# A change to a kernel

A Trainium2 kernel in raw Bass. Each change is traced through the code before it is run; then its result is given, and at the end why.

## The inputs

From the reference program:

~~~python
kernel_name = 'mk_flamingo_gated_d1_seqx_r8_492b33'
~~~

The reference program's inputs, by name, type and shape:

~~~text
x: float32 [16, 100, 128]
ctx_768: float32 [16, 1444, 96]
g_xattn: float32 [1]
g_ffn: float32 [1]
L0_xattn_w_q: float32 [128, 1024]
L0_xattn_w_k: float32 [96, 1024]
L0_xattn_w_v: float32 [96, 1024]
L0_xattn_w_o: float32 [1024, 128]
L0_xattn_b_o: float32 [128]
L0_ffn_norm1_w: float32 [128]
L0_ffn_norm2_w: float32 [128]
L0_ffn_wq: float32 [128, 128]
L0_ffn_wk: float32 [128, 128]
L0_ffn_wv: float32 [128, 128]
L0_ffn_wo: float32 [128, 128]
L0_ffn_router_w: float32 [128, 8]
L0_ffn_sh_gate: float32 [128, 256]
L0_ffn_sh_up: float32 [128, 256]
L0_ffn_sh_down: float32 [256, 128]
L0_ffn_e_gate: float32 [8, 128, 256]
L0_ffn_e_up: float32 [8, 128, 256]
L0_ffn_e_down: float32 [8, 256, 128]
~~~

## The kernel

This version passes the check below. Parts that the changes do not touch are left out, as marked.

~~~python
from contextlib import ExitStack
from math import log
import concourse.bass as bass
from concourse import mybir
F32 = mybir.dt.float32
F16 = mybir.dt.float16
ALU = mybir.AluOpType
ACT = mybir.ActivationFunctionType
AX = mybir.AxisListType
LN_EPS = 1e-5
RMS_EPS = 1e-6
P = 128
def flamingo_kernel(nc, x, ctx, g_xattn, g_ffn, w_q, w_k, w_v, w_o, b_o, norm1_w, norm2_w,
                    wq, wk, wv, wo, router_w, sh_gate, sh_up, sh_down, e_gate, e_up, e_down, out):
    B, S, D = x.shape
    KV, C = ctx.shape[1:]
    DH = 64
    H = w_q.shape[1] // DH
    DS = D // H
    E, _, F = e_gate.shape
# ... lines 21 to 25 left out
    GW = 4 * S
    ROWS = H * S
    UNITS = 2 * CH
    RT = -(-ROWS // P)
    MW = 512
    MP = -(-KV // MW)
    SHIFT = 10 * log(2.0) * DH ** 0.5
    YB = [(0, 1, 2), (3, 4, 5), (6, 7)]
    YW = D + 1
    EU = (E + 1) * NF
    plan = {i: [] for i in range(UNITS)}
# ... lines 37 to 53 left out
    F_LOAD = {0: .3, 1: 2.1, 6: 0, 7: 0, 8: 0, 9: 0, 10: .6, 11: .3, 12: .3, 13: .3}
    LOAD = {"t": .7, "q": .6, "y0": 0.55, "y1": 0.55, "ln": .5, "xf": .4, "rs": .5, "h2": .2}
    load = {i: sum(F_LOAD.get(u[1], 1.1) if u[0] == "f" else LOAD[u[0]] for u in plan[i]) for i in plan}
# ... lines 57 to 64 left out
    for i in share:
        for _ in range(share[i]):
            plan[i].append(("p", n))
            n += 1
    plan[21].append(("m", 0))
    ROUTER = ["max", "sub", "sum", "inv", "prob", "best0", "tie0", "rank0", "first0", "pick0", "drop",
              "best1", "tie1", "rank1", "first1", "pick1", "gap", "norm", "weight0", "weight1",
              "weigh0", "weigh1", "add", "shared"]
    RT_CUTS = [0, 2, 5, 7, 9, 11, 13, 15, 17, 19, 22, 24]
    RT_UNITS = len(RT_CUTS) - 1
    RT_EXPS = {0: "sub", 7: "gap"}
# ... lines 76 to 81 stand in the diff
    for n, unit in enumerate([("y1", 0), ("y1", 1), ("y1", 2), ("ln", 0), ("xf", 0)] + [("f", n) for n in range(13)] +
                             [("rs", 0), ("h2", 0), ("f", 13), ("r", 1)]):
        LAST.append(unit)
        at_most = {'y1': 1, 'ln': 4, 'xf': 0, 'rs': 2, 'h2': 0, 'r': 99, ('f', 2): 0, ('f', 3): 0, ('f', 4): 0, ('f', 5): 0, ('f', 10): 2}.get(unit if unit[0] == "f" else unit[0], 1)
        for _ in range(at_most):
# ... lines 87 to 96 stand in the diff
    A_LAST = sum(u[0] in KINDS_LAST for u in flat)
    AT_FIRST = len(PREP)
    AT_LOOP = AT_FIRST + A_FIRST
    END = AT_LOOP + A * (B - 2) + A_LAST
    TOTAL = END + sum(u[0] not in NO_BANK for u in LAST)
# ... lines 102 to 116 left out
    def aux_base(b, kind):
        fixed = {"prep": (0, 0), "first": (AT_FIRST, AT_FIRST), "end": (END, END - 4 * (B - 2) - 4)}
        return fixed.get(kind) or ((b - 1) * A + AT_LOOP, (b - 1) * (A - 4) + AT_LOOP)
    ODD = {"prep": 0, "first": AT_FIRST % 2, "odd": AT_LOOP % 2, "even": (AT_LOOP + A) % 2,
           "last": (AT_LOOP + A * (B - 2)) % 2, "end": END % 2}
    def batch_of(unit, b):
        return b + {"t": 1, "q": 1, "p": 1, "m": 1, "y0": 0}.get(unit[0], -1)
    F_STEPS = ["stats", "aggr", "xf", "h", "qT", "v", "mx0", "mx1", "mx2", "mx3", "rc",
               "stats2", "aggr2", "h2"]
# ... lines 126 to 138 stand in the diff
    NW_PARTS = 6
    with ExitStack() as stack:
        def sb(name, shape, dt=F32):
            return stack.enter_context(nc.sbuf_tensor(name, shape, dt))
        def sem(name):
            return stack.enter_context(nc.semaphore(name))
        ident = sb("ident", [P, P])
        ident16 = sb("ident16", [P, P], F16)
        head_mask = sb("head_mask", [P, H])
        minus_half = sb("minus_half", [P, H])
        x1 = sb("x1", [S, B, D])
        x2 = sb("x2", [S, B, D])
        xlnT = sb("xlnT", [D, B * S])
        h2T = sb("h2T", [D, B * S])
        Mh = sb("Mh", [D, H, C])
        Nh = sb("Nh", [C + 1, H, YW])
# ... lines 155 to 172 left out
        n1 = sb("n1", [D, 1])
        n2 = sb("n2", [D, 1])
        sw = sb("sw", [D, 4, D])
# ... lines 176 to 180 left out
        xf = sb("xf", [S, D])
# ... lines 182 to 196 left out
        w_hi = [sb(f"{w}_hi", [P, E + 1, F], F16) for w in ("wg", "wu", "wd")]
        w_lo = [sb(f"{w}_lo", [P, E + 1, F], F16) for w in ("wg", "wu", "wd")]
        h_hi = sb("h_hi", [D, B * S], F16)
        h_lo = sb("h_lo", [D, B * S], F16)
        rw = sb("rw", [D, E])
        gx = sb("gx", [P, 1])
        gf = sb("gf", [P, 1])
        tx = sb("tx", [P, 1])
        tf = sb("tf", [P, 1])
# ... lines 206 to 222 stand in the diff
            return c * NPS + (P_STEPS.index(name) + 1)
        def pcol(name):
            k = P_STEPS.index(name)
            return ps[:, k:k + 1]
        def lo_made(b, i):
            if i < 0:
                return lo_made(b - 1, i + UNITS)
            by_pool = sum(u < i for u in LO_POOL)
# ... lines 231 to 233 left out
        def set_wait(eng, signal, order, name):
            eng.wait_ge(signal, order.index(name) + 1)
        def wait_apart(eng, signal, value):
            if not isinstance(value, int):
                value = eng.to_reg(value)
                eng.wait_ge(w_in, 16)
# ... lines 240 to 254 left out
        def run_aux(aux, units, b, kind, parity):
# ... lines 256 to 258 left out
            for u in units:
# ... lines 260 to 262 left out
                last = order[k - 2] if k >= 2 else None
# ... lines 264 to 268 left out
        def cut(q, n):
            return slice(q * n, q * n + n) if isinstance(q, int) else bass.ds(q * n, n)
        def tok(b):
            return slice(b * S, b * S + S) if isinstance(b, int) else bass.ds(b * S, S)
        def bat(b, n=1):
            return slice(b, b + n) if isinstance(b, int) else bass.ds(b, n)
        def kc(j):
            m = P if j < FULL else REM
            return slice(j * P, j * P + m), m
        def part_cols(part):
            return slice(PARTS[part][0] * S, PARTS[part][1] * S)
# ... lines 280 to 286 stand in the diff
            return t[:, :, :].rearrange("p e f -> p (e f)").bitcast(F32)[0:rows, 0:width]
        wk_nat = as_f32(w_hi[0], C, H * DH)
        wv_nat = as_f32(w_hi[1], C, H * DH)
        wo_nat = as_f32(w_hi[2], P, H // 2 * D).rearrange("p (a d) -> p a d", d=D)
        wqT = as_f32(w_lo[0], P, H // 2 * D).rearrange("p (a d) -> p a d", d=D)
        wkT = as_f32(w_lo[1], P, H // 2 * C).rearrange("p (a c) -> p a c", c=C)
        wvT = as_f32(w_lo[2], P, H // 2 * C).rearrange("p (a c) -> p a c", c=C)
        xc = x2
        lnsum = sb("lnsum", [S, B])
        lnvar = sb("lnvar", [S, B])
        lnr = sb("lnr", [S, B])
        bot = sb("bot", [S, D])
        sqb = sb("sqb", [S, B, D])
# ... lines 300 to 307 left out
        comb = xlnT[0:S, 3 * B * E:3 * B * E + B * (E + 1)].rearrange("p (b e) -> p b e", e=E + 1)
# ... lines 309 to 312 left out
        def probs_rest(eng, engine, b, i):
            m = kc(i % CH)[1]
            eng.wait_ge(probs_hi, b * UNITS + (i + 1))
            if not (isinstance(b, int) and b == 0 and i < 3):
# ... lines 317 to 322 stand in the diff
        def _(sp):
            def load(dst, src, signal=w_in):
                sp.dma_start(dst, src).then_inc(signal, 16)
            def load_ctx(b):
                sp.dma_start(ctx_nat[:, 0:FULL, :], ctx[bat(b), 0:FULL * P, :].rearrange(
                    "b (p j) c -> p (b j) c", j=FULL)).then_inc(ctx_in, 16)
                sp.dma_start(ctx_nat[0:REM, FULL, :], ctx[bat(b), FULL * P:KV, :].rearrange(
                    "b r c -> (b r) c")).then_inc(ctx_in, 16)
            def send_row(b, parity, free):
                sp.wait_ge(aux_free, free + 1)
# ... lines 333 to 347 stand in the diff
            load(n2[:, :], norm2_w.rearrange("(p a) -> p a", a=1), e_in)
            load(rw[:, :], router_w, e_in)
            for dst, many, one in ((wg, e_gate, sh_gate), (wu, e_up, sh_up)):
                load(dst[:, 0:E, :], many.rearrange("e d f -> d e f"), e_in)
                load(dst[:, E, :], one, e_in)
            for e in range(E):
                load(wd[:, e, :, :], e_down[e].rearrange("(a p) d -> p a d", p=P), e_in)
            load(wd[:, E, :, :], sh_down.rearrange("(a p) d -> p a d", p=P), e_in)
            def load_after(b):
                sp.wait_ge(hi_out, b * 7 + 3)
                sp.wait_ge(split, (b + 1) * len(CTX_PARTS))
                load_ctx(b + 1)
            def row_of(b, kind, parity):
                if kind != "first":
                    sp.wait_ge(scores, b * UNITS)
# ... lines 363 to 374 left out
            for q in range(4):
                sp.wait_ge(fin, q + 1)
                sp.dma_start(out[4 * q:4 * q + 4].rearrange("b s d -> s b d"),
                             sqb[:, 4 * q:4 * q + 4, :]).then_inc(out_done, 16)
            sp.wait_ge(out_done, 64)
        @block.gpsimd
        def _(pool):
            g = nc.gpsimd
            def step(name, ins):
                ins.then_inc(set_pool, 1)
                set_wait(pool, set_pool, SET_POOL, name)
            def select(t, base, pattern, cm, op, fill):
                return g.affine_select(out=t[:, :], in_=t[:, :], compare_op=op, fill=fill, base=base,
                                       pattern=pattern, channel_multiplier=cm)
            step("-1/2", g.memset(minus_half[:, :], -0.5))
            step("zero ident", g.memset(ident[:, :], 0.0))
# ... lines 391 to 398 stand in the diff
            for q in range(2):
                step(f"ones cT{q}", g.memset(cT_hi[q][C:C + 1, :], 1.0))
                step(f"pad c_hi{q}", g.memset(c_hi[q][:, :, C:P], 0.0))
                step(f"ones c_hi{q}", g.memset(c_hi[q][:, :, C:C + 1], 1.0))
                step(f"pad c_lo{q}", g.memset(c_lo[q][:, :, C:P], 0.0))
            step("mx", g.memset(mx[:, :, :], 0.0))
            step("ones v9", g.memset(v9[:, :, DS:DS + 1], 1.0))
            step("ones mask", g.memset(head_mask[:, :], 1.0))
            step("mask above", select(head_mask, 0, [[-DS, H]], 1, ALU.is_ge, 0.0))
            step("head_mask", select(head_mask, DS - 1, [[DS, H]], -1, ALU.is_ge, 0.0))
            def ctx_lo(b, parity):
                pool.wait_ge(ctx_hi, b + 1)
                for r, js in CTX_PARTS:
                    g.tensor_tensor(c_lo[parity][0:r, js, 0:C], ctx_nat[0:r, js, :],
                                    c_hi[parity][0:r, js, 0:C], ALU.subtract).then_inc(split, 1)
            def add_heads(b, half, n, free_of):
                done = b * 2 * HALF + half * HALF
                def add(n, to, x, y):
                    if n:
                        wait_apart(pool, y_add, done + n)
                    g.tensor_tensor(to, x, y, ALU.add).then_inc(y_add, 1)
                y = y_sb[:, (half * len(YB) + n) % 2, :, :]
                pool.wait_ge(aux_free, free_of((f"y{half}", n)))
# ... lines 422 to 427 left out
            def small(c, name, ins):
                ins.then_inc(pool_step, 1)
                wait_apart(pool, pool_step, p_at(c, name))
            half = minus_half[0:S, 0:1]
            def norm_1(c):
                var = aggr[:, 1:2]
                wait_apart(pool, f_step, f_at(c, "aggr"))
                small(c, "var+eps", g.tensor_scalar(pcol("var+eps"), var, LN_EPS, None, ALU.add))
                small(c, "rstd", g.tensor_tensor(pcol("rstd"), pcol("var+eps"), half, ALU.pow))
                small(c, "rstd2", g.tensor_tensor(pcol("rstd2"), pcol("rstd"), pcol("rstd"), ALU.mult))
                small(c, "ms", g.tensor_tensor(pcol("ms"), pcol("rstd2"), var, ALU.mult))
                small(c, "ms+eps", g.tensor_scalar(pcol("ms+eps"), pcol("ms"), RMS_EPS, None, ALU.add))
                small(c, "r", g.tensor_tensor(pcol("r"), pcol("ms+eps"), half, ALU.pow))
                small(c, "rr", g.tensor_tensor(pcol("rr"), pcol("r"), pcol("rstd"), ALU.mult))
            def norm_2(c):
                pool.wait_ge(f_step, f_at(c, "aggr2"))
                small(c, "mean2", g.tensor_tensor(pcol("mean2"), aggr2[:, 0:1], aggr2[:, 0:1], ALU.mult))
                small(c, "ms2", g.tensor_tensor(pcol("ms2"), pcol("mean2"), aggr2[:, 1:2], ALU.add))
                small(c, "ms2+eps", g.tensor_scalar(pcol("ms2+eps"), pcol("ms2"), RMS_EPS, None, ALU.add))
                small(c, "r2", g.tensor_tensor(pcol("r2"), pcol("ms2+eps"), half, ALU.pow))
            ctx_lo(0, 0)
            step("n1", g.tensor_scalar(sw[:, 0:3, :], sw[:, 0:3, :], n1[:, 0:1], None, ALU.mult))
            for e in range(E):
                step(f"rank of {e}", g.memset(rt_no[:, e:e + 1], float(E - e)))
            pool.wait_ge(e_in, 16 * E_LOADS)
            step("rw", g.tensor_scalar(rw[:, :], rw[:, :], n2[:, 0:1], None, ALU.mult))
            def inputs_lo(part):
                cols = part_cols(part)
                pool.wait_ge(h_hi_out, part + 1)
                g.tensor_tensor(h_lo[:, cols], h2T[:, cols], h_hi[:, cols], ALU.subtract).then_inc(h_lo_out, 1)
            def hidden_lo(q, n):
                pool.wait_ge(hid_hi_out, q * EU + (n + 1))
# ... lines 460 to 467 stand in the diff
                    return base + at[unit][1] + 1
                if kind != "first":
                    for n in range(len(YB)):
                        add_heads(b - 1, 1, n, free_of)
# ... lines 472 to 477 stand in the diff
                        inputs_lo(0)
                    if i in LO_POOL:
                        probs_rest(pool, g, b, i)
                if kind != "first":
# ... lines 482 to 485 left out
            for kind, n in LAST:
# ... lines 487 to 492 left out
                elif kind == "e" and 0 <= n - 2 < EU:
# ... lines 494 to 496 left out
                for n in range(EU):
                    hidden_lo(q, n)
            groups(pool, group)
        @block.tensor
# ... lines 501 to 541 stand in the diff
                cols, m = kc(j)
                if isinstance(b, int) and b == 0 and i < 2:
                    pass
                else:
                    pe.wait_ge(probs_hi, b * UNITS + (i - 1))
                if i == 0:
                    pe.wait_ge(row_in, (b + 1) * 32)
                s = i % 2
                outs = [psum[0:m, 2 * s + k, 0:GW] for k in range(2)]
# ... lines 551 to 557 left out
                t.then_inc(scores, 1)
            def pv_unit(b, parity, i, between=lambda: None):
# ... lines 560 to 562 left out
                if i == 0:
                    pe.wait_ge(split, (b + 1) * len(CTX_PARTS))
                if j == 0 and not (isinstance(b, int) and b == 0 and i == 0):
                    pe.wait_ge(acc_out, b * 2 + i // CH)
# ... lines 567 to 573 left out
                t.then_inc(pv, 1)
# ... lines 575 to 583 left out
            def down(q, n):
                e, f = divmod(n, NF)
                pe.wait_ge(hid_lo_out, q * EU + (n + 1))
                if f == 0 and e >= 2:
                    pe.wait_ge(sum2, q * 4 * (E + 1) + 4 * (e - 1))
                elif f == 0:
                    wait_past(pe, sum2, q * 4 * (E + 1))
# ... lines 591 to 596 left out
            def aux(seq, free, par, unit, b, parity, out_of, last):
                kind, n = unit
                if kind == "e":
                    if n == 0:
                        pe.wait_ge(w_split, 3 * NW_PARTS)
                        pe.wait_ge(h_lo_out, 1)
                        pe.wait_ge(probs_hi, B * UNITS)
                    if n < EU:
                        gate_up(0, n)
                    if n == LAG:
                        pe.wait_ge(acc_out, B * 2)
# ... lines 608 to 611 left out
                if not (isinstance(seq, int) and seq < 2):
                    pe.wait_ge(*last)
                bank = psum[:, AUXB + par, :]
                if kind == "t":
                    if n == 0:
                        pe.wait_ge(ctx_in, (b + 1) * 32)
# ... lines 618 to 624 left out
                elif kind == "p":
                    rt, part = divmod(n, MP)
                    if n == 0:
                        pe.wait_ge(aux_free, free)
                    r = rows_of(rt)
                    w = min(MW, KV - part * MW)
                    t = mm(bank[0:r, 0:w], qk_hi[parity][0:C, rt * P:rt * P + r],
                           cT_hi[parity][0:C, part * MW:part * MW + w], start=True, stop=True)
# ... lines 633 to 641 stand in the diff
                elif kind in ("y0", "y1"):
                    half = int(kind[1])
                    if n == 0:
                        pe.wait_ge(acc_out, b * 2 + (half + 1))
                    for k, h in enumerate(YB[n]):
                        t = mm(bank[0:S, k * YW:(k + 1) * YW], acc_sb[half][:, h // 4, (h % 4) * S:(h % 4 + 1) * S],
                               Nh[:, half * HALF + h, :], start=True, stop=True)
                elif n == 0:
                    pe.wait_ge(f_step, f_at(b, "h"))
                    t = tr(bank[:, 0:S], hn[:, :], ident[0:S, 0:S])
                elif n == 1:
                    pe.wait_ge(aux_free, out_of(("f", 0)))
# ... lines 654 to 656 left out
                elif n < 6:
                    if n == 2:
                        pe.wait_ge(aux_free, out_of(("f", 1)))
# ... lines 660 to 670 left out
                elif n == 11:
                    pe.wait_ge(aux_free, out_of(("f", 10)))
                    t = tr(bank[:, 0:S], sctx[:, :, :].rearrange("p h d -> p (h d)"), ident[0:S, 0:S])
                elif n == 12:
                    pe.wait_ge(aux_free, out_of(("f", 11)))
                    t = mm(bank[0:S, 0:D], sctxT[:, :], sw[:, 3, :], start=True, stop=True)
                else:
                    pe.wait_ge(f_step, f_at(b, "h2"))
                    t = tr(bank[:, 0:S], hn2[:, :], ident[0:S, 0:S])
                t.then_inc(aux_full, 1)
# ... lines 681 to 702 left out
                        gate_up(q, n)
                    if n >= LAG:
                        down(q, n - LAG)
            groups(pe, group, lambda: pe.wait_ge(h_lo_out, 2))
# ... lines 707 to 715 stand in the diff
                if kind == "t":
                    w = min(512, KV - 512 * n)
                    a(cT_hi[parity][0:C, 512 * n:512 * n + w], psum[0:C, AUXB + par, 0:w], ACT.Copy).then_inc(hi_out, 1)
                else:
                    a(qk_hi[parity][0:C, GW * n:GW * (n + 1)], psum[0:C, AUXB + par, 0:GW], ACT.Copy).then_inc(hi_out, 1)
            def ctx_hi_parts(b, kind, parity):
                act.wait_ge(ctx_in, (b + 1) * 32)
                if kind not in ("prep", "first"):
                    act.wait_ge(pv, (b - 1) * UNITS)
                for r, js in CTX_PARTS:
                    ins = a(c_hi[parity][0:r, js, 0:C], ctx_nat[0:r, js, :], ACT.Copy)
                ins.then_inc(ctx_hi, 1)
            def probs(b, i):
                m = kc(i % CH)[1]
                act.wait_ge(scores, b * UNITS + (i + 1))
                if not (isinstance(b, int) and b == 0 and i < 3):
                    act.wait_ge(*lo_made(b, i - 3))
                    act.wait_ge(pv, b * UNITS + (i - 2))
                src = psum[0:m, 2 * (i % 2):2 * (i % 2) + 2, 0:GW]
                a(p32[0:m, i % 3, :, :], src, ACT.Exp, scale=DH ** -0.5)
                a(p_hi[0:m, i % 3, :, :], src, ACT.Exp, scale=DH ** -0.5).then_inc(probs_hi, 1)
            def acc_evac(b, half):
                act.wait_ge(pv, b * UNITS + (half + 1) * CH)
                a(acc_sb[half][:, :, :], psum[0:C + 1, ACCB:ACCB + 2, 0:GW], ACT.Copy).then_inc(acc_out, 1)
            def self_exp(free, c, g):
                act.wait_ge(aux_free, free + 1)
                a(ex[:, g, :, :], ex[:, g, :, :], ACT.Exp, scale=DS ** -0.5).then_inc(exp_out, 1)
            def hidden_hi(q, n):
                act.wait_ge(hid, q * EU + (n + 1))
                wait_past(act, down_full, q * EU + max(n - (HS - 1), 0))
                a(hid_hi[:, n % HS, :], hidden[:, n % 3, :], ACT.Copy).then_inc(hid_hi_out, 1)
            def silu_unit(q, n):
                act.wait_ge(gu_full, q * EU + (n + 1))
                wait_past(act, hid, q * EU + max(n - 2, 0))
                a(silu[:, n % 3, :], psum[:, 2 * (n % 2), 0:GW], ACT.Silu).then_inc(silu_out, 1)
            def router_exp_step(part, n):
                if n in RT_EXPS:
                    act.wait_ge(top, part * len(ROUTER) + (ROUTER.index(RT_EXPS[n]) + 1))
                    bs = slice(*PARTS[part])
                    t = rt_p[:, bs, :] if RT_EXPS[n] == "sub" else rt_e[:, bs]
                    a(t, t, ACT.Exp).then_inc(router_exp, 1)
            def aux(seq, free, par, unit, b, parity, out_of, last):
# ... lines 758 to 761 left out
                elif unit[0] == "r":
                    cols = part_cols(unit[1])
                    act.wait_ge(aux_free, free)
                    a(h_hi[:, cols], h2T[:, cols], ACT.Copy).then_inc(h_hi_out, 1)
# ... lines 766 to 772 left out
                elif by_act(unit):
                    act.wait_ge(aux_full, seq + 1)
                    a(pT[:, unit[1] - 6, :], psum[0:S, AUXB + par, 0:GW], ACT.Copy).then_inc(pt_out, 1)
            set_wait(act, set_pool, SET_POOL, "pad c_lo1")
            ctx_hi_parts(0, "prep", 0)
            run_aux(aux, PREP, 0, "prep", 0)
            def body(b, kind, parity):
                for i in range(UNITS):
# ... lines 781 to 783 left out
                    if i == 2 and kind not in ("first", "last"):
                        act.wait_ge(scores, b * UNITS)
# ... lines 786 to 804 left out
        def _(dve):
            v = nc.vector
            tt, ts, stt, cp = v.tensor_tensor, v.tensor_scalar, v.scalar_tensor_tensor, v.tensor_copy
            def step(name, ins, wait=True):
# ... lines 809 to 854 stand in the diff
                w = (wg, wu, wd_flat)[k][:, es, :]
                hi, lo = w_hi[k][:, es, :], w_lo[k][:, es, :]
                done = k * NW_PARTS + n
                if n % 2 == 0:
                    ins = ts(hi, w, n2[:, 0:1], None, ALU.mult) if k < 2 else cp(hi, w)
                else:
                    dve.wait_ge(w_split, done)
                    ins = stt(lo, w, n2[:, 0:1], hi, ALU.mult, ALU.subtract) if k < 2 else \
                        tt(lo, w, hi, ALU.subtract)
                ins.then_inc(w_split, 1)
            def f_inc(ins, c, name, wait=False):
                ins.then_inc(f_step, 1)
                if wait:
                    wait_apart(dve, f_step, f_at(c, name))
            def router(part, unit):
                b0, b1 = PARTS[part]
                bs, nb = slice(b0, b1), b1 - b0
# ... lines 872 to 874 left out
                rank = rt_no[:, :].unsqueeze(1).broadcast_to([S, nb, E])
                for k in range(RT_CUTS[unit], RT_CUTS[unit + 1]):
                    name = ROUTER[k]
                    dve.wait_ge(top, part * len(ROUTER) + k) if part or k else None
                    if name in ("sum", "norm"):
                        dve.wait_ge(router_exp, 2 * part + (1 if name == "sum" else 2))
# ... lines 881 to 883 left out
                    ins = {
                        "max": lambda: v.tensor_reduce(most, p, AX.X, ALU.max),
                        "sub": lambda: tt(p, p, be(most), ALU.subtract),
                        "sum": lambda: v.tensor_reduce(most, p, AX.X, ALU.add),
# ... lines 888 to 892 left out
                        "first": lambda: v.tensor_reduce(most, pick, AX.X, ALU.max),
# ... lines 894 to 903 left out
                    ins = ins.get(name) or ins[name[:-1]]
                    ins().then_inc(top, 1)
            def hidden_unit(q, n):
                dve.wait_ge(silu_out, q * EU + (n + 1))
                wait_past(dve, hid_lo_out, q * EU + max(n - 2, 0))
                tt(hidden[:, n % 3, :], silu[:, n % 3, :], psum[:, 2 * (n % 2) + 1, 0:GW], ALU.mult).then_inc(hid, 1)
            def add_expert(q, e):
                dve.wait_ge(down_full, q * EU + NF * (e + 1))
                if e:
                    dve.wait_ge(sum2, q * 4 * (E + 1) + 4 * e)
                for k in range(4):
                    xb = x2[:, bat(q * 4 + k), :].squeeze(1)
                    w = comb[:, bat(q * 4 + k), e]
                    stt(xb, psum[0:S, ACCB + e % 2, k * D:(k + 1) * D], w, xb, ALU.mult, ALU.add).then_inc(sum2, 1)
            def result(q):
                dve.wait_ge(sum2, (q + 1) * 4 * (E + 1))
                four = cut(q, 4)
                stt(sqb[:, four, :], x2[:, four, :], tf[0:S, 0:1], x1[:, four, :], ALU.mult, ALU.add).then_inc(fin, 1)
            def aux(seq, free, par, unit, b, parity, out_of, last):
                kind, n = unit
                bank = psum[:, AUXB + par, :]
# ... lines 925 to 929 left out
                if kind == "xf":
                    dve.wait_ge(pool_step, p_at(b, "rr"))
# ... lines 932 to 936 left out
                if kind == "rs":
                    wait_apart(dve, aux_free, free)
# ... lines 939 to 941 left out
                if kind == "h2":
                    dve.wait_ge(pool_step, p_at(b, "r2"))
                    f_inc(ts(hn2[:, :], x2[:, bat(b), :].squeeze(1), pcol("r2"), None, ALU.mult), b, "h2")
                    return
                if kind in ("t", "q"):
                    dve.wait_ge(hi_out, b * 7 + (n + 1 + 3 * (kind == "q")))
                    if kind == "t":
                        cols = slice(512 * n, min(KV, 512 * (n + 1)))
                        hi, lo = cT_hi[parity][0:C, cols], cT_lo[parity][:, cols]
                        w = cols.stop - cols.start
                    else:
                        w = GW
                        hi, lo = (t[parity][0:C, GW * n:GW * (n + 1)] for t in (qk_hi, qk_lo))
                    tt(lo, bank[0:C, 0:w], hi, ALU.subtract).then_inc(aux_free, 1)
                    return
# ... lines 957 to 962 stand in the diff
                    if n >= 5 and n % 2 == 1:
                        add_expert(0, (n - 5) // 2)
                    if n == EU + 3:
                        result(0)
                    return
# ... lines 968 to 973 stand in the diff
                    dve.wait_ge(aux_free, free + 1)
                    return
                if kind == "p":
                    rt, part = divmod(n, MP)
                    w = min(MW, KV - part * MW)
                    r = rows_of(rt)
                    v.tensor_reduce(mx[0:r, rt, part:part + 1], bank[0:r, 0:w], AX.X, ALU.max)\
                        .then_inc(aux_free, 1)
                    if n == NPU - 1:
                        dve.wait_ge(aux_free, free + 1)
                        v.tensor_reduce(mx_row[:, :], mx[:, :, :], AX.X, ALU.max).then_inc(max_step, 1)
                        dve.wait_ge(max_step, b * 2 + 1)
                        ts(mneg[:, :], mx_row[:, :], -1.0, SHIFT, ALU.mult, ALU.add).then_inc(max_step, 1)
                elif kind == "m":
                    if not (isinstance(b, int) and b == 0):
                        dve.wait_ge(row_in, b * 32)
                    cp(mrow[:, :], bank[0:RT, 0:P // 2].bitcast(F16)).then_inc(aux_free, 1)
                elif kind in ("y0", "y1"):
                    half = int(kind[1])
                    nh = len(YB[n])
                    heads = bank[0:S, 0:nh * YW].rearrange("p (k w) -> p k w", w=YW)
                    at = half * len(YB) + n
                    dve.wait_ge(aux_free, free)
                    v.reciprocal(y_rc[:, 0:nh], heads[:, :, D]).then_inc(y_rcp, 1)
                    if not (isinstance(b, int) and b == 0 and at < 2):
                        dve.wait_ge(y_add, b * 2 * HALF + (Y_READ[at - 2] - 2 * HALF * (at < 2)))
                    dve.wait_ge(y_rcp, b * 2 * len(YB) + (at + 1))
                    tt(y_sb[:, at % 2, 0:nh, :], heads[:, :, 0:D],
                       y_rc[:, 0:nh].unsqueeze(2).broadcast_to([S, nh, D]), ALU.mult).then_inc(aux_free, 1)
                elif n == 0:
                    cp(hT[:, :], bank[:, 0:S]).then_inc(aux_free, 1)
                elif n == 1:
                    f_inc(cp(qT[:, :], bank[:, 0:S]), b, "qT")
                    f_inc(cp(v9[:, :, 0:DS], bank[0:S, 2 * P:3 * P].rearrange("p (h d) -> p h d", d=DS)), b, "v")
                    tt(kbd[:, :, :], bank[:, P:P + S].unsqueeze(1).broadcast_to([P, H, S]),
                       head_mask[:, :].unsqueeze(2).broadcast_to([P, H, S]), ALU.mult).then_inc(aux_free, 1)
                elif n < 6:
# ... lines 1011 to 1013 left out
                    tt(ex[:, g, :, :], sc, mx4[:, g, :].unsqueeze(2).broadcast_to([S, 4, S]),
                       ALU.subtract).then_inc(aux_free, 1)
                elif n == 10:
                    o9 = bank[0:S, 0:H * (DS + 1)].rearrange("p (h d) -> p h d", d=DS + 1)
                    f_inc(v.reciprocal(s_rc[:, :], o9[:, :, DS]), b, "rc", True)
                    tt(sctx[:, :, :], o9[:, :, 0:DS], s_rc[:, :].unsqueeze(2).broadcast_to([S, H, DS]),
                       ALU.mult).then_inc(aux_free, 1)
                elif n == 11:
                    cp(sctxT[:, :], bank[:, 0:S]).then_inc(aux_free, 1)
                elif n == 12:
                    tt(x2[:, bat(b), :].squeeze(1), bank[0:S, 0:D], xf[:, :], ALU.add).then_inc(aux_free, 1)
                else:
                    cp(h2T[:, tok(b)], bank[:, 0:S]).then_inc(aux_free, 1)
            run_aux(aux, PREP, 0, "prep", 0)
            def body(b, kind, parity):
                for i in range(UNITS):
                    one, two, three = steps(kind)[0][i]
                    run_aux(aux, one, b, kind, parity)
                    if i and i - 1 not in LO_POOL:
                        probs_rest(dve, v, b, i - 1)
# ... lines 1034 to 1040 stand in the diff
                    run_aux(aux, three, b, kind, parity)
            batches(dve, body)
            probs_rest(dve, v, B - 1, UNITS - 1)
            run_aux(aux, LAST, B, "end", 0)
            def group(q):
# ... lines 1046 to 1060 left out
def kernel(**inputs):
# ... lines 1062 to 1067 left out
    for name in _INS:
        a = _np.ascontiguousarray(inputs[name])
        arrays[f"in_{name}_dram"] = a
        args.append(nc.dram_tensor(f"in_{name}_dram", a.shape, _mybir.dt.from_np(a.dtype), kind="ExternalInput").ap())
    for i, (shape, dtype) in enumerate(_OUTS):
        dt = _mybir.dt.from_np(_np.dtype(dtype))
        args.append(nc.dram_tensor(f"out_{i}_dram", shape, dt, kind="ExternalOutput").ap())
# ... lines 1075 to 1077 left out
~~~

## The check

Each version is built for the chip and then run in the instruction-level simulator with its race detector on. The run must end, and the outputs must be finite and agree with the reference within bounds. A version can fail by a data race, a semaphore race, a deadlock, NaN or inf, wrong values, a read of memory that it has not written, or a refusal by the build. The simulator fills memory that was never written with NaN and refuses most reads of bytes that still belong to an earlier tile.

## Change 1, to the kernel above

~~~diff
--- before.py
+++ after.py
@@ -76,6 +76,14 @@
     plan[2].append(("r", 0))
     for n in range(RT_UNITS):
         plan[4 + n].append(("rt", n))
+    for n in range(1, 4):
+        plan[2 * n - 2].append(("la", n))
+        plan[2 * n - 1].append(("lb", n))
+        plan[2 * n + 2].append(("lc", n))
+        plan[2 * n + 3].append(("x", n))
+    for n in range(4):
+        plan[10 + n].append(("nh", n))
+        plan[13 + n].append(("x1", n))
     PREP = [("t", n) for n in range(3)] + [("q", n) for n in range(4)] + \
            [("p", n) for n in range(NPU)] + [("m", 0)]
     LAST = []
@@ -87,10 +95,11 @@
             m = sum(u[0] == "e" for u in LAST)
             if m < EU + 4:
                 LAST.append(("e", m))
-    NO_BANK = ("ln", "xf", "rs", "h2", "rt", "e")
-    KINDS_FIRST = ("y0", "t", "q", "p", "m")
-    KINDS_MID = KINDS_FIRST + ("y1", "f", "ln", "xf", "rs", "h2")
-    KINDS_LAST = ("y0", "y1", "f", "r") + NO_BANK
+    NO_BANK = ("ln", "xf", "rs", "h2", "rt", "e", "la", "lb", "lc", "x1")
+    PREPARE = ("y0", "t", "q", "p", "m")
+    KINDS_FIRST = PREPARE + ("la", "lb", "lc", "x", "nh", "x1")
+    KINDS_MID = PREPARE + ("y1", "f", "ln", "xf", "rs", "h2")
+    KINDS_LAST = ("y0", "y1", "f", "r", "ln", "xf", "rs", "h2", "rt")
     flat = [u for i in range(UNITS) for u in plan[i] if u[0] not in NO_BANK]
     A = sum(u[0] in KINDS_MID for u in flat)
     A_FIRST = sum(u[0] in KINDS_FIRST for u in flat)
@@ -126,13 +135,16 @@
     NFS = len(F_STEPS)
     P_STEPS = ["var+eps", "rstd", "rstd2", "ms", "ms+eps", "r", "rr", "mean2", "ms2", "ms2+eps", "r2"]
     NPS = len(P_STEPS)
-    SET_POOL = ["-1/2", "zero ident", "ident", "zero ident16", "ident16", "lnr", "Nh right", "Nh below",
+    SET_POOL = ["-1/2", "zero ident", "ident", "zero ident16", "ident16", "lnr0", "Nh right", "Nh below",
                 "Nh corner", "ones cT0", "pad c_hi0", "ones c_hi0", "pad c_lo0", "ones cT1", "pad c_hi1",
                 "ones c_hi1", "pad c_lo1", "mx", "ones v9", "ones mask", "mask above", "head_mask",
-                "n1"] + [f"rank of {e}" for e in range(E)] + ["rw"]
-    SET_DVE = ["sum", "mean", "centred", "square", "sumsq", "lnvar", "xln", "bot", "wqT", "wkT", "wvT",
-               "xlnT0", "xlnT1", "Mh0", "Mh1", "Nh0", "Nh1", "xlnT2", "xlnT3", "x1"]
-    SET_PE = ["wqT", "wkT", "wvT", "xlnT0", "xlnT1", "Mh", "Nh", "xlnT2", "xlnT3"]
+                "n1"] + [f"rank of {e}" for e in range(E)] + ["rw", "lnr1", "lnr2", "lnr3"]
+    LN_A, LN_B = ["sum", "mean", "centred"], ["square", "sumsq", "lnvar"]
+    SET_DVE = [f"{n}0" for n in LN_A + LN_B] + ["wqT", "xln0", "bot", "xlnT0", "Mh0"] + \
+              [f"{n}{g}" for g, ns in ((1, LN_A), (1, LN_B), (2, LN_A), (2, LN_B), (1, ["xln"]), (3, LN_A), (3, LN_B),
+                                       (2, ["xln"]), (3, ["xln"])) for n in ns] + [f"x1 {g}" for g in range(4)]
+    SET_ACT = ["tx", "tf", "wkT", "wvT", "Mh1"]
+    SET_PE = ["wqT", "wkT", "wvT", "xlnT0", "Mh"]
     Y_READ = [2, 5, 7, 10, 13, 15]
     LAG = 3
     HS = 6
@@ -206,17 +218,17 @@
         bo = sb("bo", [S, D])
         psum = stack.enter_context(nc.psum_tensor("psum", [P, 8, 512], F32))
         ACCB, AUXB = 4, 6
-        names = ["w_in", "e_in", "set_pool", "set_dve", "set_act", "set_pe",
+        names = ["wqk_in", "x_in", "w_in", "e_in", "set_pool", "set_dve", "set_act", "set_pe",
                  "ctx_in", "row_in", "split", "scores", "probs_hi", "probs_lo", "pv", "acc_out",
                  "aux_full", "aux_free", "hi_out", "max_step", "y_rcp", "f_step", "pool_step",
                  "exp_out", "pt_out", "lo_pool", "ctx_hi", "y_add", "w_split", "h_hi_out", "router_exp", "h_lo_out", "hid_hi_out", "hid_lo_out", "top", "gu_full", "silu_out", "hid", "down_full", "sum2",
                  "fin", "out_done"]
         sm = {n: sem(n) for n in names}
-        w_in, e_in, set_pool, set_dve, set_act, set_pe = (sm[n] for n in names[:6])
-        ctx_in, row_in, split, scores, probs_hi, probs_lo, pv, acc_out = (sm[n] for n in names[6:14])
-        aux_full, aux_free, hi_out, max_step, y_rcp, f_step, pool_step = (sm[n] for n in names[14:21])
+        wqk_in, x_in, w_in, e_in, set_pool, set_dve, set_act, set_pe = (sm[n] for n in names[:8])
+        ctx_in, row_in, split, scores, probs_hi, probs_lo, pv, acc_out = (sm[n] for n in names[8:16])
+        aux_full, aux_free, hi_out, max_step, y_rcp, f_step, pool_step = (sm[n] for n in names[16:23])
         exp_out, pt_out, lo_pool, ctx_hi, y_add, w_split, h_hi_out, router_exp, h_lo_out, hid_hi_out, hid_lo_out, top, gu_full, silu_out, hid, down_full, sum2, fin, out_done = \
-            (sm[n] for n in names[21:])
+            (sm[n] for n in names[23:])
         def f_at(c, name):
             return c * NFS + (F_STEPS.index(name) + 1)
         def p_at(c, name):
@@ -280,7 +292,7 @@
         def rows_of(t):
             return min(P, ROWS - t * P)
         CTX_PARTS = ((P, slice(0, FULL)), (REM, slice(FULL, CH)))
-        W_LOADS, E_LOADS = 13, 2 * 2 + E + 1 + 2
+        WQK_LOADS, X_LOADS, W_LOADS, E_LOADS = 2, 6, 6, 2 * 2 + E + 1 + 2
         PARTS = ((0, B - 4), (B - 4, B))
         wq_nat = p32[:, :, :, :].rearrange("p a k w -> p (a k w)")[:, 0:H * DH]
         def as_f32(t, rows, width):
@@ -317,6 +329,8 @@
                 eng.wait_ge(pv, b * UNITS + (i - 2))
             engine.tensor_tensor(p_lo[0:m, i % 3, :, :], p32[0:m, i % 3, :, :], p_hi[0:m, i % 3, :, :],
                                  ALU.subtract).then_inc(lo_made(b, i)[0], 1)
+        Mh_r = Mh[:, :, :].rearrange("p (a r) c -> p r a c", r=2)
+        Nh_r = Nh[0:C, :, :].rearrange("p (a r) c -> p r a c", r=2)
         wd_flat = wd[:, :, :, :].rearrange("p e a d -> p e (a d)")
         block = stack.enter_context(nc.Block())
         @block.sync
@@ -333,15 +347,16 @@
                 sp.dma_start(qk_hi[parity][C:C + 1, 0:(RT - 1) * P], mrow[0:RT - 1, :]).then_inc(row_in, 16)
                 sp.dma_start(qk_hi[parity][C:C + 1, (RT - 1) * P:ROWS],
                              mrow[RT - 1:RT, 0:rows_of(RT - 1)]).then_inc(row_in, 16)
-            load(x1[:, :, :], x.rearrange("b s d -> s b d"))
+            load(wq_nat, w_q, wqk_in)
+            load(wk_nat[:, :], w_k, wqk_in)
+            load(x1[:, 0:4, :], x[0:4].rearrange("b s d -> s b d"), x_in)
+            load(wv_nat[:, :], w_v, x_in)
+            load(gx[:, :], g_xattn.partition_broadcast(P), x_in)
+            load(gf[:, :], g_ffn.partition_broadcast(P), x_in)
+            load(bo[:, :], b_o.partition_broadcast(S), x_in)
             load_ctx(0)
-            load(wq_nat, w_q)
-            load(wk_nat[:, :], w_k)
-            load(wv_nat[:, :], w_v)
-            load(wo_nat[:, :, :], w_o.rearrange("(a k) d -> k a d", k=P))
-            load(gx[:, :], g_xattn.partition_broadcast(P))
-            load(gf[:, :], g_ffn.partition_broadcast(P))
-            load(bo[:, :], b_o.partition_broadcast(S))
+            load(wo_nat[:, :, :], w_o.rearrange("(a k) d -> k a d", k=P), x_in)
+            load(x1[:, 4:B, :], x[4:B].rearrange("b s d -> s b d"))
             load(n1[:, :], norm1_w.rearrange("(p a) -> p a", a=1))
             for k, w in enumerate((wq, wk, wv, wo)):
                 load(sw[:, k, :], w)
@@ -391,8 +406,10 @@
             step("ident", select(ident, 0, [[-1, P]], 1, ALU.not_equal, 1.0))
             step("zero ident16", g.memset(ident16[:, :], 0.0))
             step("ident16", select(ident16, 0, [[-1, P]], 1, ALU.not_equal, 1.0))
-            set_wait(pool, set_dve, SET_DVE, "lnvar")
-            step("lnr", g.tensor_tensor(lnr[:, :], lnvar[:, :], minus_half[0:S, :], ALU.pow))
+            def token_rstd(n):
+                set_wait(pool, set_dve, SET_DVE, f"lnvar{n}")
+                step(f"lnr{n}", g.tensor_tensor(lnr[:, cut(n, 4)], lnvar[:, cut(n, 4)], minus_half[0:S, 0:4], ALU.pow))
+            token_rstd(0)
             step("Nh right", g.memset(Nh[:, :, D:YW], 0.0))
             step("Nh below", g.memset(Nh[C:C + 1, :, 0:D], 0.0))
             step("Nh corner", g.memset(Nh[C:C + 1, :, D:YW], 1.0))
@@ -460,8 +477,13 @@
                 g.tensor_tensor(hid_lo[:, n % HS, :], hidden[:, n % 3, :], hid_hi[:, n % HS, :],
                                 ALU.subtract).then_inc(hid_lo_out, 1)
             def body(b, kind, parity):
+                if kind == "first":
+                    token_rstd(1)
                 if kind != "last":
                     ctx_lo(b + 1, 1 - parity)
+                if kind == "first":
+                    token_rstd(2)
+                    token_rstd(3)
                 at = steps(kind)[1]
                 base = aux_base(b, kind)[1]
                 def free_of(unit):
@@ -472,6 +494,8 @@
                     norm_1(b - 1)
                 for i in range(UNITS):
                     if i == Y0_AT:
+                        if kind == "first":
+                            set_wait(pool, set_dve, SET_DVE, "x1 3")
                         for n in range(len(YB)):
                             add_heads(b, 0, n, free_of)
                     if i == 9 and kind == "last":
@@ -501,41 +525,32 @@
         def _(pe):
             mm = nc.tensor.matmul
             tr = nc.tensor.transpose
-            pe.wait_ge(w_in, 16 * W_LOADS)
+            pe.wait_ge(wqk_in, 16 * WQK_LOADS)
             set_wait(pe, set_pool, SET_POOL, "ident16")
             for a in range(H // 2):
                 t = tr(psum[:, a // 4, (a % 4) * D:(a % 4) * D + D], wq_nat[:, a * P:(a + 1) * P], ident[:, :])
             t.then_inc(set_pe, 1)
             for k, w in enumerate((wk_nat, wv_nat)):
+                if w is wv_nat:
+                    pe.wait_ge(x_in, 16 * X_LOADS)
                 for a in range(H // 2):
                     t = tr(psum[:, 2 + 2 * k + a // 4, (a % 4) * C:(a % 4) * C + C],
                            w[:, a * P:(a + 1) * P], ident[0:C, 0:C])
                 t.then_inc(set_pe, 1)
-            set_wait(pe, set_dve, SET_DVE, "xln")
-            for g in range(2):
-                for k in range(4):
-                    t = tr(psum[:, AUXB + g, k * S:(k + 1) * S], xc[:, 4 * g + k, :], ident[0:S, 0:S])
-                t.then_inc(set_pe, 1)
-            set_wait(pe, set_dve, SET_DVE, "wkT")
+            set_wait(pe, set_dve, SET_DVE, "xln0")
+            for k in range(4):
+                t = tr(psum[:, AUXB, k * S:(k + 1) * S], xc[:, k, :], ident[0:S, 0:S])
+            t.then_inc(set_pe, 1)
+            set_wait(pe, set_dve, SET_DVE, "wqT")
+            set_wait(pe, set_act, SET_ACT, "wkT")
             for r in range(2):
                 for a in range(H // 2):
                     rs = slice(DH * r, DH * r + DH)
                     t = mm(psum[:, 2 * r + a // 4, (a % 4) * C:(a % 4) * C + C], wqT[rs, a, :], wkT[rs, a, :],
                            start=True, stop=True)
             t.then_inc(set_pe, 1)
-            set_wait(pe, set_dve, SET_DVE, "xlnT1")
-            for r in range(2):
-                for a in range(H // 2):
-                    rs = slice(DH * r, DH * r + DH)
-                    t = mm(psum[0:C, 4 + 2 * r + a // 4, (a % 4) * D:(a % 4) * D + D], wvT[rs, a, :],
-                           wo_nat[rs, a, :], start=True, stop=True)
-            t.then_inc(set_pe, 1)
-            set_wait(pe, set_dve, SET_DVE, "Mh1")
-            for g in range(2, 4):
-                for k in range(4):
-                    t = tr(psum[:, g - 2, k * S:(k + 1) * S], xc[:, 4 * g + k, :], ident[0:S, 0:S])
-                t.then_inc(set_pe, 1)
-            set_wait(pe, set_dve, SET_DVE, "xlnT3")
+            set_wait(pe, set_dve, SET_DVE, "Mh0")
+            set_wait(pe, set_act, SET_ACT, "Mh1")
             set_wait(pe, set_pool, SET_POOL, "head_mask")
             def score_unit(b, parity, i):
                 g, j = divmod(i, CH)
@@ -633,9 +648,19 @@
                 elif kind == "m":
                     pe.wait_ge(max_step, (b + 1) * 2)
                     t = tr(bank[0:RT, 0:P // 2].bitcast(F16), mneg[:, :], ident16[:, :])
+                elif kind == "x":
+                    set_wait(pe, set_dve, SET_DVE, f"xln{n}")
+                    for k in range(4):
+                        t = tr(bank[:, k * S:(k + 1) * S], xc[:, 4 * n + k, :], ident[0:S, 0:S])
+                elif kind == "nh":
+                    r, a0 = n // 2, 4 * (n % 2)
+                    for a in range(a0, a0 + 4):
+                        rs = slice(DH * r, DH * r + DH)
+                        t = mm(bank[0:C, (a - a0) * D:(a - a0 + 1) * D], wvT[rs, a, :], wo_nat[rs, a, :],
+                               start=True, stop=True)
                 elif kind == "r":
                     if n == 0:
-                        set_wait(pe, set_pool, SET_POOL, SET_POOL[-1])
+                        set_wait(pe, set_pool, SET_POOL, "rw")
                     pe.wait_ge(aux_free, free)
                     for k in range(*PARTS[n]):
                         t = mm(bank[0:S, k * E:(k + 1) * E], h2T[:, tok(k)], rw[:, :], start=True, stop=True)
@@ -707,9 +732,17 @@
         @block.scalar
         def _(act):
             a = nc.scalar.activation
-            act.wait_ge(w_in, 16 * W_LOADS)
+            act.wait_ge(x_in, 16 * X_LOADS)
             a(tx[:, :], gx[:, :], ACT.Tanh).then_inc(set_act, 1)
             a(tf[:, :], gf[:, :], ACT.Tanh).then_inc(set_act, 1)
+            set_wait(act, set_pe, SET_PE, "wkT")
+            a(wkT[:, :, :].rearrange("p (a k) c -> p a (k c)", a=2), psum[:, 2:4, 0:4 * C], ACT.Copy).then_inc(set_act, 1)
+            set_wait(act, set_pe, SET_PE, "wvT")
+            a(wvT[:, :, :].rearrange("p (a k) c -> p a (k c)", a=2), psum[:, 4:6, 0:4 * C], ACT.Copy).then_inc(set_act, 1)
+            set_wait(act, set_pe, SET_PE, "Mh")
+            for k in range(2):
+                ins = a(Mh_r[:, 1, 4 * k:4 * k + 4, :], psum[:, 2 + k, 0:4 * C].rearrange("p (k c) -> p k c", c=C), ACT.Copy)
+            ins.then_inc(set_act, 1)
             def evac_hi(seq, par, unit, parity):
                 kind, n = unit
                 act.wait_ge(aux_full, seq + 1)
@@ -809,46 +842,36 @@
                 ins.then_inc(set_dve, 1)
                 if wait:
                     set_wait(dve, set_dve, SET_DVE, name)
-            def per_token(t):
-                return t.unsqueeze(2).broadcast_to([S, B, D])
-            dve.wait_ge(w_in, 16 * W_LOADS)
-            step("sum", v.tensor_reduce(lnsum[:, :], x1[:, :, :], AX.X, ALU.add))
-            step("mean", ts(lnsum[:, :], lnsum[:, :], 1.0 / D, None, ALU.mult))
-            step("centred", tt(xc[:, :, :], x1[:, :, :], per_token(lnsum[:, :]), ALU.subtract))
-            step("square", tt(sqb[:, :, :], xc[:, :, :], xc[:, :, :], ALU.mult))
-            step("sumsq", v.tensor_reduce(lnvar[:, :], sqb[:, :, :], AX.X, ALU.add))
-            step("lnvar", ts(lnvar[:, :], lnvar[:, :], 1.0 / D, LN_EPS, ALU.mult, ALU.add))
-            set_wait(dve, set_pool, SET_POOL, "lnr")
-            step("xln", tt(xc[:, :, :], xc[:, :, :], per_token(lnr[:, :]), ALU.mult))
-            dve.wait_ge(set_act, 1)
-            step("bot", ts(bot[:, :], bo[:, :], tx[0:S, 0:1], None, ALU.mult))
+            def layernorm(n, part):
+                bs = cut(n, 4)
+                xg, cg, sq = x1[:, bs, :], xc[:, bs, :], sqb[:, bs, :]
+                def per_token(t):
+                    return t[:, bs].unsqueeze(2).broadcast_to([S, 4, D])
+                if part == "a":
+                    step(f"sum{n}", v.tensor_reduce(lnsum[:, bs], xg, AX.X, ALU.add))
+                    step(f"mean{n}", ts(lnsum[:, bs], lnsum[:, bs], 1.0 / D, None, ALU.mult))
+                    step(f"centred{n}", tt(cg, xg, per_token(lnsum), ALU.subtract))
+                elif part == "b":
+                    step(f"square{n}", tt(sq, cg, cg, ALU.mult))
+                    step(f"sumsq{n}", v.tensor_reduce(lnvar[:, bs], sq, AX.X, ALU.add))
+                    step(f"lnvar{n}", ts(lnvar[:, bs], lnvar[:, bs], 1.0 / D, LN_EPS, ALU.mult, ALU.add))
+                else:
+                    set_wait(dve, set_pool, SET_POOL, f"lnr{n}")
+                    step(f"xln{n}", tt(cg, cg, per_token(lnr), ALU.mult))
+            dve.wait_ge(x_in, 16 * X_LOADS)
+            layernorm(0, "a")
+            layernorm(0, "b")
             set_wait(dve, set_pe, SET_PE, "wqT")
             step("wqT", cp(wqT[:, :, :].rearrange("p (a k) d -> p a (k d)", a=2), psum[:, 0:2, :]))
-            set_wait(dve, set_pe, SET_PE, "wkT")
-            step("wkT", cp(wkT[:, :, :].rearrange("p (a k) c -> p a (k c)", a=2), psum[:, 2:4, 0:4 * C]))
-            set_wait(dve, set_pe, SET_PE, "wvT")
-            step("wvT", cp(wvT[:, :, :].rearrange("p (a k) c -> p a (k c)", a=2), psum[:, 4:6, 0:4 * C]))
-            for g in range(2):
-                set_wait(dve, set_pe, SET_PE, f"xlnT{g}")
-                step(f"xlnT{g}", cp(xlnT[:, g * GW:(g + 1) * GW], psum[:, AUXB + g, 0:GW]))
-            Mh_r = Mh[:, :, :].rearrange("p (a r) c -> p r a c", r=2)
-            Nh_r = Nh[0:C, :, :].rearrange("p (a r) c -> p r a c", r=2)
+            layernorm(0, "c")
+            set_wait(dve, set_act, SET_ACT, "tx")
+            step("bot", ts(bot[:, :], bo[:, :], tx[0:S, 0:1], None, ALU.mult))
+            set_wait(dve, set_pe, SET_PE, "xlnT0")
+            step("xlnT0", cp(xlnT[:, 0:GW], psum[:, AUXB, 0:GW]))
             set_wait(dve, set_pe, SET_PE, "Mh")
-            for r in range(2):
-                cp(Mh_r[:, r, 0:4, :], psum[:, 2 * r, 0:4 * C].rearrange("p (k c) -> p k c", c=C))
-                step(f"Mh{r}", cp(Mh_r[:, r, 4:8, :],
-                                  psum[:, 2 * r + 1, 0:4 * C].rearrange("p (k c) -> p k c", c=C)))
-            set_wait(dve, set_pe, SET_PE, "Nh")
-            for r in range(2):
-                for h in range(2):
-                    ins = ts(Nh_r[:, r, 4 * h:4 * h + 4, 0:D],
-                             psum[0:C, 4 + 2 * r + h, :].rearrange("p (k c) -> p k c", c=D),
-                             tx[0:C, 0:1], None, ALU.mult)
-                step(f"Nh{r}", ins)
-            for g in range(2, 4):
-                set_wait(dve, set_pe, SET_PE, f"xlnT{g}")
-                step(f"xlnT{g}", cp(xlnT[:, g * GW:(g + 1) * GW], psum[:, g - 2, 0:GW]))
-            step("x1", tt(x1[:, :, :], x1[:, :, :], bot[:, :].unsqueeze(1).broadcast_to([S, B, D]), ALU.add))
+            for k in range(2):
+                ins = cp(Mh_r[:, 0, 4 * k:4 * k + 4, :], psum[:, k, 0:4 * C].rearrange("p (k c) -> p k c", c=C))
+            step("Mh0", ins)
             set_wait(dve, set_pool, SET_POOL, "head_mask")
             def split_weights(k, n):
                 es = slice(n // 2 * 3, n // 2 * 3 + 3)
@@ -957,6 +980,15 @@
                 if kind == "rt":
                     router(0, n)
                     return
+                if kind in ("la", "lb", "lc"):
+                    if n == 1 and kind == "la":
+                        dve.wait_ge(w_in, 16 * W_LOADS)
+                    layernorm(n, kind[1])
+                    return
+                if kind == "x1":
+                    xg = x1[:, cut(n, 4), :]
+                    step(f"x1 {n}", tt(xg, xg, bot[:, :].unsqueeze(1).broadcast_to([S, 4, D]), ALU.add))
+                    return
                 if kind == "e":
                     if 0 <= n - 1 < EU:
                         hidden_unit(0, n - 1)
@@ -968,6 +1000,13 @@
                 if by_act(unit):
                     return
                 dve.wait_ge(aux_full, seq + 1)
+                if kind == "x":
+                    cp(xlnT[:, cut(n, GW)], bank[:, 0:GW]).then_inc(aux_free, 1)
+                    return
+                if kind == "nh":
+                    ts(Nh_r[:, n // 2, 4 * (n % 2):4 * (n % 2) + 4, 0:D], bank[0:C, :].rearrange("p (k c) -> p k c", c=D),
+                       tx[0:C, 0:1], None, ALU.mult).then_inc(aux_free, 1)
+                    return
                 if kind == "r":
                     cp(rt_p[:, slice(*PARTS[n]), :], bank[0:S, 0:B * E].rearrange("p (b e) -> p b e", e=E)
                        [:, slice(*PARTS[n]), :]).then_inc(aux_free, 1)
@@ -1034,7 +1073,7 @@
                     elif not i and kind != "first":
                         probs_rest(dve, v, b - 1, UNITS - 1)
                     run_aux(aux, two, b, kind, parity)
-                    if kind == "first" and 0 <= i - 4 < 3 * NW_PARTS:
+                    if kind == "last" and 0 <= i - 4 < 3 * NW_PARTS:
                         if i == 4:
                             dve.wait_ge(e_in, 16 * E_LOADS)
                         split_weights(*divmod(i - 4, NW_PARTS))
~~~

### Trace

1. Hunks in order.
 - Plan: adds `la`, `lb`, `lc`, `x` (n=1..3), `nh` and `x1` (n=0..3).
 - Kinds: `NO_BANK`, `PREPARE`, `KINDS_FIRST`, `KINDS_LAST`.
 - Step lists: `SET_POOL` gains lnr0..3; `SET_DVE` is rebuilt; `SET_ACT` is new; `SET_PE` is shorter.
 - Semaphores: `wqk_in` and `x_in` added, unpack slices moved by two.
 - Load counts become 2, 6, 6; `Mh_r`/`Nh_r` are hoisted.
 - SP: `x1` is loaded in two parts, and the other loads are reordered over three semaphores.
 - Pool: `token_rstd` per group of four batches; a wait for `"x1 3"`.
 - PE: setup in banks 0-6; `x` and `nh` in the aux banks 6/7; `r` waits for `"rw"`.
 - ACT: tanh after `x_in`; evacuates wkT, wvT, Mh1.
 - DVE: grouped layernorm; new aux evacuations; `split_weights` goes to kind `"last"`.

2. Load counts. `x_in` carries x1[0:4], wv, gx, gf, bo, wo = 6, so 96. `wqk_in` carries wq and wk, 32. `w_in` carries x1[4:B], n1 and four `sw` loads = 6, so 96. The old total, 13, was x1, wq, wk, wv, wo, gx, gf, bo, n1 and four `sw`; all are still loaded. The unpack slices 8, 8, 7 end at 23, which agrees with `names[23:]`. The counts hold.

3. Order of `SET_DVE`. The code gives sum0, mean0, centred0, square0, sumsq0, lnvar0, wqT, xln0, bot, xlnT0, Mh0, and the list is the same. Afterwards the plan gives la1 at 0, lb1 at 1, la2 at 2, lb2 at 3, then at 4 la3 and lc1. The loop for n=1 appends lc1 to plan[4] before n=3 appends la3, so lc1 precedes la3. The list has (1, xln) then (3, LN_A): it agrees. At 5: lb3; at 6: lc2; at 8: lc3; then x1 0..3 at 13..16. Equal to the list, provided that `steps` keeps plan order (its lines are left out).

4. PSUM setup. wqT transposes fill banks 0-1, wkT 2-3, wvT 4-5, xlnT0 bank 6. Mh with r=0 overwrites banks 0-1, and PE has waited for DVE `"wqT"`; r=1 overwrites 2-3 after ACT `"wkT"`. Could ACT and DVE collide when Mh is evacuated? DVE reads `psum[:, k]`, banks 0-1, and ACT reads `psum[:, 2 + k]`, banks 2-3. Before the scores PE waits for `"Mh0"` and for `"Mh1"`, the last ACT step, so banks 4-5 were emptied by ACT's wvT as well. Bank 6 was emptied by xlnT0, which precedes Mh0 on `set_dve`. Each row half has its own banks, so no row tiles share one. Closed.

5. `nh` units. n=0: r=0, a 0..3; n=2: r=1, a 0..3; n=3: a 4..7. Each writes [C, 512] fp32, exactly one bank, with one row half. `Nh_r[:, n // 2, 4*(n%2):...]` is the matching head set. wvT and wo_nat alias `w_lo[2]` and `w_hi[2]`, which `split_weights` overwrites; that now runs in kind `"last"`, far behind the aux evacuation of `nh`. i runs from 4 to 21 there, and `plan[21]` exists, so all 18 parts are made before `e` waits for `3 * NW_PARTS`. Closed.

6. Aux counts. `A_FIRST` gains 3 `x` and 4 `nh`; neither is in `KINDS_MID`, so A is unchanged. `AT_LOOP`, `END` and `ODD` are derived from it. The free count subtracts only the four ACT units of `f`, none of which is in the first batch.

7. Pool's wait for lnvar 1..3 and for `"x1 3"`: could it block the lo parts that ACT needs? DVE must reach unit 5 for lnvar3, and unit 16 for x1 3, while ACT's `probs(i)` needs `lo_made(i-3)`. `LO_POOL`, `Y0_AT` and the split into one/two/three stand in lines left out. This stays an open risk.

8. Which engines relied on the removed all-inclusive `w_in` waits? Before, PE, ACT and DVE each waited for `w_in` at 208. Pool waited for `"lnvar"` on `set_dve`, and DVE had passed `dve.wait_ge(w_in, 16 * W_LOADS)` before it. So Pool inherited all 13 loads by that chain, n1 and sw among them.

9. The same chain after the change. Pool's `token_rstd(0)` waits for `lnvar0`. DVE reaches it behind `dve.wait_ge(x_in, 16 * X_LOADS)` only. The next Pool lines are memsets and selects, then `ctx_lo(0, 0)` with `pool.wait_ge(ctx_hi, b + 1)`. ACT gives `ctx_hi` after `x_in`, `set_pe` up to `"Mh"`, `"pad c_lo1"` and `ctx_in`; PE's steps up to Mh waited for `wqk_in`, `x_in`, Pool's `"ident16"` and DVE/ACT steps. None of these passes `w_in`.

10. Then comes `step("n1", g.tensor_scalar(sw[:, 0:3, :], sw[:, 0:3, :], n1[:, 0:1], None, ALU.mult))`. It reads `n1` and reads and overwrites `sw[:, 0:3]`, whose loads increment `w_in`. Does another line close it? The `e_in` wait comes after this step. The `w_in` wait of 16 in `wait_apart` is for register values only; here the values are ints, and 16 of 96 would not cover these loads. DVE's own `w_in` wait is in `la` 1, in the first batch, and Pool waits for nothing of it before this step.

11. Does queue order help? The `sw` loads are issued on SP after the ctx loads, so `ctx_in` at 32 says nothing about them; the Trainium skill, on DMA ordering, gives the completion semaphore as the only order an author has, even on one queue. Thus six DMAs write x1[4:B], n1 and sw with nothing ordering four of them (n1, sw 0..2) before Pool's access. The data may well have landed by then, but the access is unordered on every schedule.

12. Other `w_in` users: x1[4:B] is first read by `sum1`, behind the DVE wait. `tx` is waited for by `set_act` before bot. These close.

13. Forecast: the unordered Pool access to n1 and sw against their DMA writes is certain, ahead of the possible deadlock of step 7. A read that truly precedes the DMA would meet unwritten bytes, but ctx work delays Pool, so the race report is the likelier first failure.

Verdict before the run: it fails with a data race (chance of passing: 5 in 100).

### Result

The version failed with a data race.

~~~text
RaceCondition: Single-core race (core 0)
READ(sw) without proper synchronization with prior op WRITE(sw) that updates w_in to 48, but this READ only waited on w_in >= 0. The prior op is SDMA packets on HWDGE queue of SP (qSPDynamicHW) engines 0,1,2,3,4,5,6,7,8,9,10,11,12,13,14,15 (#12 on engine 0).
Prior Instruction I-64 :  SP DMACopy out=[dt.float32@sw_set:[[512, 128], [1, 128]]] in=[dt.float32@in_L0_ffn_wq_dram_set:[[128, 128], [1, 128]]] queue=qSPDynamicHW mode=Copy oob_is_err=True cce_op=AluOpType.bypass single_packet=False ant_dge_precooked=True  update:S[w_in]+=16
Current Instruction I-245 :  PL TensorScalarPtr out=[dt.float32@sw_set:[[512, 128], [1, 384]]] in=[dt.float32@sw_set:[[512, 128], [1, 384]], dt.float32@n1_set:[[1, 128], [1, 1]]] op0=AluOpType.mult reverse0=False op1=AluOpType.bypass reverse1=False apply_transpose=False is_tensor_scalar_addr=False is_scalar_tensor_tensor=False is_tensor_tensor_scan=False negate_second_output=False  update:S[set_pool]++1
~~~

## Trying a fix

Steps 9 and 10 found this fault. I-245 is Pool's `step("n1", ...)`. I-64 loads `wq` into `sw[:, 0, :]`, the third load on `w_in` after `x1[:, 4:B, :]` and `n1`, hence 48. Pool's bound was 0; it needs all six loads, 96.

~~~diff
--- before.py
+++ after.py
@@ -464,4 +464,5 @@
                 small(c, "r2", g.tensor_tensor(pcol("r2"), pcol("ms2+eps"), half, ALU.pow))
             ctx_lo(0, 0)
+            pool.wait_ge(w_in, 16 * W_LOADS)
             step("n1", g.tensor_scalar(sw[:, 0:3, :], sw[:, 0:3, :], n1[:, 0:1], None, ALU.mult))
             for e in range(E):
~~~

Six loads raise `w_in` to exactly 96, so Pool's full wait orders `n1` and all of `sw` before the multiply. It also precedes Pool's later waits for 16 in `wait_apart`. SP issues these loads without a printed wait on Pool, so the new wait should not close a cycle. The remaining risk is step 7: `token_rstd(2)` and `token_rstd(3)` may hold back Pool's lo parts, which depends on the left-out `LO_POOL`. A pass is likely. Chance of passing: 88 in 100.

The patched version passed the check.

The pass confirms that a full `w_in` wait before the `n1` step closes the race; the patched version was not run on a chip. The patch cures the fault and keeps the split loads. On Pool it gives up any overlap of the `n1` step with the loads of `x1[4:B]` and `sw[:, 3, :]`, which that step does not touch. The forecast's deadlock risk rested on the left-out `LO_POOL`; no deadlock showed.

## Why change 1 failed

The rule is on the Trainium skill's DMA page: only the full completion count shows that the data has landed. Before the change Pool inherited that count, 208, through DVE's `"lnvar"`, without a full wait of its own. A chip is exposed too: Pool could scale stale bytes, or a late DMA could overwrite scaled weights. No chip run is shown, so whether that happens in a given run is open.

The trace in hindsight. The forecast was right. Steps 8 to 11 decided it and hold. Step 3 assumed that `steps` keeps plan order, and step 7 left a deadlock open because `LO_POOL`, `Y0_AT` and the split into parts stand in left-out lines. The patched version keeps all of that and only adds a wait, so in the simulator neither doubt is a fault.

To carry over. When one load semaphore is split into several, list every engine that reads or overwrites a loaded buffer, including those that inherited the wait through another engine's step, and check that its chain still reaches a count of the semaphore that load now increments which cannot be reached before that load has landed.
